# A change to a kernel

A Trainium2 kernel in raw Bass. Each change is traced through the code before it is run; then its result is given, and at the end why.

## The inputs

From the reference program:

~~~python
kernel_name = 'mk_decoder_postln_d1_seqx_r8_96b1c9'
~~~

The reference program's inputs, by name, type and shape:

~~~text
x: float32 [8, 128, 512]
ctx_1024: float32 [8, 128, 128]
mask_SxS2_ff0: float32 [128, 128]
L0_attn_attn_qkvw: float32 [512, 1536]
L0_attn_attn_qkvb: float32 [1536]
L0_attn_attn_ow: float32 [512, 512]
L0_attn_attn_ob: float32 [512]
L0_ffn_weight: float32 [512, 512]
L0_ffn_bias: float32 [512]
L0_ffn_gate_w: float32 [8, 512]
L0_ffn_in_channel_scale: float32 [8, 512]
L0_ffn_out_channel_scale: float32 [8, 512]
~~~

## The kernel

This version passes the check below. Parts that the changes do not touch are left out, as marked.

~~~python
from contextlib import ExitStack
import concourse.bass as bass
from concourse import mybir
F32 = mybir.dt.float32
F32R = mybir.dt.float32r
BF16 = mybir.dt.bfloat16
ALU = mybir.AluOpType
ACT = mybir.ActivationFunctionType
AX = mybir.AxisListType
P = 128
B = 8
GB = 2
NG = B // GB
TOK = GB * P
H = 512
KT = H // P
HEADS = 32
HD = H // HEADS
KVH = 8
HT = P // HD
E = 8
NPART = 3
SR = 6 * HD
SM = SR + NPART
VW = 32
NP = 2
EPS = 1e-5
LOWEST = -3.0e38
QBLK = 3 * H
# ... lines 30 to 54 left out
    def before(self, i, unit):
        lag = self.slot[unit][1]
        if isinstance(i, int):
            return self.count[unit, i + lag]
        base, per = self.count[unit, 1], self.count[unit, 2] - self.count[unit, 1]
        return i * per + (base + (lag - 1) * per)
    def bank(self, *name):
        return self.slot[name][0]
    def wait_full(self, eng, i, *name):
        eng.wait_ge(self.full[self.bank(*name)], self.before(i, name) + 1)
    def wait_emptied(self, eng, i, *name):
        eng.wait_ge(self.empty[self.bank(*name)], self.before(i, name) + 1)
    def wait_free(self, eng, i, *name):
        n = self.before(i, name)
        if not isinstance(n, int) or n > 0:
            eng.wait_ge(self.empty[self.bank(*name)], n)
    def is_full(self, *name):
        return self.full[self.bank(*name)], 1
    def is_empty(self, *name):
        return self.empty[self.bank(*name)], 1
NOT_IN_RING = ("xb", "lc", "n1", "n2", "n3")
ORDER_C = [("small",)] + [("swt", k) for k in range(4)]
def schedule():
    s = []
    def a(name, *idx, lag=0):
        s.append(("A", lag, name, *idx))
    def b(name, *idx):
        s.append(("B", 1, name, *idx))
# ... lines 83 to 85 left out
    b("xt", 0); b("ctx")
    a("op", 1, lag=1)
    a("q", 1)
    a("n1", 1, lag=1)
    a("v", 0)
    b("xt", 1)
    a("xb")
    a("q", 2)
    a("q", 3)
    for g in range(8):
        b("s", 0, g)
        if g == 3:
            a("v", 1)
    a("lc")
    for g in range(8):
        b("s", 1, g)
        if g == 3:
            b("mt", 0)
    beside = {
        (0, 1): lambda: b("mt", 1),
        (1, 1): lambda: b("ot", 0, 0), (1, 2): lambda: b("ot", 0, 1), (1, 3): lambda: a("mt", 0), (1, 4): lambda: b("n2", 0),
    }
    for j in range(3):
        a("s", 0, j)
    for q in range(GB):
        for j in range(HT):
            n = q * HT + j + 3
# ... lines 113 to 115 left out
            if j >= 1:
                b("pv", q, j - 1)
            if (q, j) in beside:
                beside[q, j]()
        b("pv", q, HT - 1)
    beside = {
        (0, 0): [("B", "ot", 1, 0)], (0, 1): [("B", "ot", 1, 1)], (0, 2): [("A", "mt", 1)],
        (0, 3): [("B", "n2", 1)],
        (0, 5): [("B", "cx", 0)], (0, 6): [("B", "cx", 1)], (0, 7): [("B", "rl")],
        (1, 0): [("A", "ot", 0, 0)], (1, 1): [("A", "ot", 0, 1), ("B", "rt")],
        (1, 3): [("A", "ct", 0)], (1, 4): [("B", "rr")],
        (1, 5): [("A", "op", 0)], (1, 6): [("B", "is", 0)], (1, 7): [("B", "is", 1)],
    }
# ... lines 129 to 131 left out
            if j >= 1:
                a("pv", q, j - 1)
            for th, *name in beside.get((q, j), []):
                (a if th == "A" else b)(*name)
        a("pv", q, HT - 1)
    a("n1", 0)
    b("os", 0)
    b("ff", 0)
    a("ot", 1, 0)
    a("ot", 1, 1)
    b("os", 1)
    b("ff", 1)
    b("n3", 0)
    b("n3", 1)
    return s
def first_turn():
    s = [x for x in schedule() if x[1] == 0]
    def insert(at, steps):
        k = s.index(at)
        s[k:k] = [("C", 0, *x) for x in steps]
    insert(("A", 0, "q", 0), [("small",)])
    insert(("A", 0, "q", 2), [("mask",), ("ow",)])
    insert(("A", 0, "s", 0, 0), [("sign",)])
    insert(("A", 0, "s", 1, 0), [("swt", 0), ("swt", 1)])
    insert(("A", 0, "st", 0, 0), [("swt", 2), ("swt", 3), ("scales",)])
    return s
def all_turns():
    return [(0, first_turn())] + [(t, schedule()) for t in range(1, NG)] + [(NG, [x for x in schedule() if x[1] == 1])]
def full_order(thread):
    return [tuple(x[2:]) for x in schedule() if x[0] == thread and x[2] not in NOT_IN_RING + ("pv",)]
def decoder_layer(nc, x, ctx_1024, mask, qkvw, qkvb, ow, ob, fw, fb, gate_w, in_cs, out_cs, out, scr_q, scr_k, scr_x, scr_c):
    es = ExitStack()
    with es:
        def sb(name, shape, dt):
            return es.enter_context(nc.sbuf_tensor(name, shape, dt))
        def sem(name):
            return es.enter_context(nc.semaphore(name))
# ... lines 169 to 190 left out
        xb = sb("xb", [P, GB, H], F32)
        xH = sb("xH", [P, KT, TOK], F32R)
        xL = sb("xL", [P, KT, TOK], F32R)
        qs = sb("qs", [P, HT, KT, TOK], BF16)
        ks = sb("ks", [P, HT, KT, TOK], BF16)
        qp = sb("qp", [P, NPART, KT, TOK], BF16)
        kp = sb("kp", [P, NPART, KT, TOK], BF16)
# ... lines 198 to 203 left out
        mra = sb("mra", [NPART * HEADS, GB, P], BF16)
# ... lines 205 to 208 left out
        x1 = sb("x1", [P, GB, H], F32)
        sta = sb("sta", [P, 6], F32)
        mva = sb("mva", [P, GB, 2], F32)
        rsa = sb("rsa", [P, GB, 2], F32)
        c_in = sb("c_in", [P, GB, P], F32)
        c_perm = sb("c_perm", [P, GB, P], F32)
        qx = sb("qx", [P, GB, HT, KT, P], BF16)
        kx = sb("kx", [P, KVH, TOK], BF16)
        cp = sb("cp", [P, NPART, TOK], BF16)
        rc = sb("rc", [P, TOK], F32)
        wide_b = sb("wide_b", [P, 2, H], F32)
        vx = sb("vx", [P, GB, KVH, VW], F32)
        pb = sb("pb", [P, NP, H], F32)
        nmb = sb("nmb", [P, GB, HEADS], F32)
        npb = sb("npb", [P, GB, NPART, HEADS], BF16)
        nrb = sb("nrb", [P, 2, HEADS], F32)
        mrb = sb("mrb", [NPART * HEADS, GB, P], BF16)
# ... lines 226 to 233 left out
        sl = sb("sl", [P, GB], F32)
        rl = sb("rl", [P, GB], F32)
        rt = sb("rt", [P, GB, E], F32)
        rtH = sb("rtH", [P, GB, E], F32R)
        rts = sb("rts", [P, GB, 4, E], F32)
        rT = sb("rT", [4 * E, TOK], F32R)
        osb = sb("osb", [P, H], F32)
        def at(name, shape, dt, host, skip=0):
            return nc.alloc_sbuf_tensor_at(name, shape, dt, offset=nc.lookup_mloc(host).addr + skip)
        KB = 1024
        wraw = at("wraw", [P, KT, QBLK], F32, qs)
        oraw = at("oraw", [P, KT, H], F32, qx)
        fraw = at("fraw", [P, KT, H], F32, qx, 8 * KB)
        sgn = at("sgn", [P, KT, H], BF16, kx)
        icr = at("icr", [4 * E, H], F32, pb)
        ocr = at("ocr", [4 * E, H], F32, pb, 2 * KB)
        cshi = at("cshi", [4 * E, H], F32R, wide_b)
        cslo = at("cslo", [4 * E, H], F32, wide_b, 2 * KB)
        graw = at("graw", [E, H], F32, x2)
        braw = at("braw", [2 * KT, P], F32, x2, 2 * KB)
        bperm = at("bperm", [2 * KT, P], F32, x2, 3 * KB)
# ... lines 255 to 258 left out
        bank_a = [es.enter_context(nc.psum_tensor(f"bank_a{k}", [P, H], F32)) for k in range(4)]
        bank_b = [es.enter_context(nc.psum_tensor(f"bank_b{k}", [P, H], F32)) for k in range(4)]
        turns = all_turns()
        ra = Ring("A", [sem(f"full_a{k}") for k in range(4)], [sem(f"empty_a{k}") for k in range(4)], turns)
        rb = Ring("B", [sem(f"full_b{k}") for k in range(4)], [sem(f"empty_b{k}") for k in range(4)], turns)
        def pa_bank(*name):
            return bank_a[ra.bank(*name)]
        def pb_bank(*name):
            return bank_b[rb.bank(*name)]
        ld_small, ld_mask, ld_ow, ld_fw, ld_cs = (sem(n) for n in ("ld_small", "ld_mask", "ld_ow", "ld_fw", "ld_cs"))
# ... lines 269 to 271 left out
        ow_high, ow_low, signs, masks = sem("ow_high"), sem("ow_low"), sem("signs"), sem("masks")
        scale_step, scales, ones_a, ones_b, picks = sem("scale_step"), sem("scales"), sem("ones_a"), sem("ones_b"), sem("picks")
        ident_step, ones_row, rows_a, rows_b = sem("ident_step"), sem("ones_row"), sem("rows_a"), sem("rows_b")
        x_loaded, xb_made, xh_made = sem("x_loaded"), sem("xb_made"), sem("xh_made")
        a_first, a_second, a_third = sem("a_first"), sem("a_second"), sem("a_third")
        q_stored, k_stored, q_stacked, k_stacked = sem("q_stored"), sem("k_stored"), sem("q_stacked"), sem("k_stacked")
        max_split_a, max_parts_a, max_stacked_a = sem("max_split_a"), sem("max_parts_a"), sem("max_stacked_a")
        pv_a, recip_a, ch_made = sem("pv_a"), sem("recip_a"), sem("ch_made")
        ln_a, rstd_step_a, rstd_a, x1_made = sem("ln_a"), sem("rstd_step_a"), sem("rstd_a"), sem("x1_made")
        c_loaded, c_permuted, vx_made = sem("c_loaded"), sem("c_permuted"), sem("vx_made")
        bias_permuted = sem("bias_permuted")
        b_first, b_second, b_third = sem("b_first"), sem("b_second"), sem("b_third")
        c_first, c_second, c_third = sem("c_first"), sem("c_second"), sem("c_third")
        x_stored, c_stored, x_stacked, c_stacked = sem("x_stored"), sem("c_stored"), sem("x_stacked"), sem("c_stacked")
        max_split_b, max_parts_b, max_stacked_b = sem("max_split_b"), sem("max_parts_b"), sem("max_stacked_b")
        pv_b, recip_b = sem("pv_b"), sem("recip_b")
        ln_b, rstd_step_b, rstd_b, x2_made, x2_biased = sem("ln_b"), sem("rstd_step_b"), sem("rstd_b"), sem("x2_made"), sem("x2_biased")
        top_made, exp_made, route_step, route_made = sem("top_made"), sem("exp_made"), sem("route_step"), sem("route_made")
        zh_made, zl_made, y_made, out_stored = sem("zh_made"), sem("zl_made"), sem("y_made"), sem("out_stored")
        def permuted(ap):
            return ap.rearrange("p (h d) -> p d h", d=HD)
        def by_head(ap):
            return ap.rearrange("p (m h d) -> p m h d", m=KT, d=HD)
        def tile_permuted(ap):
            return ap.rearrange("p (m d h) -> p m h d", m=KT, d=HD)
        def tokens(b):
            return slice(b * P, (b + 1) * P)
        def w_views(dst, src, kt, blk):
            to, of = dst[:, kt, blk * H:(blk + 1) * H], src[:, kt, blk * H:(blk + 1) * H]
            if blk == 2:
                return to, of
            return to.rearrange("p (m d h) -> p m d h", m=KT, d=HD), of.rearrange("p (m h d) -> p m d h", m=KT, d=HD)
        block = es.enter_context(nc.Block())
        @block.sync
        def _(sp):
            def load_x(i):
                sp.dma_start(x_in[:], x[GB * i:GB * (i + 1)].rearrange("b p f -> p b f")).then_inc(x_loaded, 16)
            def load_c(i):
                sp.dma_start(c_in[:], ctx_1024[GB * i:GB * (i + 1)].rearrange("b p f -> p b f")).then_inc(c_loaded, 16)
            def stack(dst, scratch, lows_first, done):
                n = 2 if lows_first else 0
                for row, first, last in ((0, 0, NPART), (3, n // 2, n // 2 + 2), (5, n, n + 1)):
                    src = scratch[first * HD:last * HD]
                    sp.dma_start(dst[row * HD:(row + last - first) * HD], src).then_inc(done, 16)
            load_x(0)
            wv = qkvw.rearrange("(kt p) n -> p kt n", p=P)
# ... lines 318 to 322 left out
            sp.dma_start(oraw[:], ow.rearrange("(kt p) n -> p kt n", p=P)).then_inc(ld_ow, 16)
            sp.dma_start(fraw[:], fw.rearrange("(ot p) n -> p ot n", p=P)).then_inc(ld_fw, 16)
            for t, steps in turns:
                for thread, lag, *step in steps:
                    i = ib = t - lag
                    name = step[0]
                    if thread == "B" and name == "xt":
                        b = step[1]
                        sp.wait_ge(b_third, GB * ib + b + 1)
                        part = slice(b * H, (b + 1) * H)
                        sp.dma_start(scr_x[ib].rearrange("(c d) h f -> (d h) c f", d=HD)[:, :, part],
                                     kp[:].rearrange("p c m t -> p c (m t)")[:, :, part]).then_inc(x_stored, 16)
                        sp.wait_ge(x_stored, 16 * (GB * ib + b + 1))
                        if ib > 0:
                            rb.wait_full(sp, ib - 1, "ff", 1)
                        stack(qx[:, b].rearrange("r h m t -> r h (m t)"), scr_x[ib][:, :, part], True, x_stacked)
                    elif thread == "B" and name == "ctx":
                        sp.wait_ge(c_third, ib + 1)
                        sp.dma_start(scr_c[ib].rearrange("(c d) h f -> (d h) c f", d=HD), cp[:]).then_inc(c_stored, 16)
                        sp.wait_ge(c_stored, 16 * (ib + 1))
                        stack(kx[:], scr_c[ib], False, c_stacked)
                    elif thread == "A" and step == ["q", 1]:
# ... lines 345 to 349 left out
                    elif thread == "A" and step == ["q", 3]:
                        sp.wait_ge(a_third, 4 * i + 4)
                        sp.dma_start(scr_k[i].rearrange("(c d) h f -> (d h) c f", d=HD),
                                     kp[:].rearrange("p c m t -> p c (m t)")).then_inc(k_stored, 16)
                        sp.wait_ge(k_stored, 16 * (i + 1))
                        stack(ks[:].rearrange("r h m t -> r h (m t)"), scr_k[i], False, k_stacked)
                    elif thread == "A" and name == "xb":
                        if i < NG - 1:
                            ra.wait_full(sp, i, "xt", 1)
                            sp.wait_ge(xb_made, GB * (i + 1))
                            load_x(i + 1)
                    elif name == "mt":
                        b = step[1]
                        k, src, dst, done, ring = (i, mra, qs, max_stacked_a, ra) if thread == "A" else (ib, mrb, qx, max_stacked_b, rb)
                        ring.wait_emptied(sp, k, "mt", b)
                        for c in range(NPART):
                            row = dst[SR + c:SR + c + 1, :, :, tokens(b)] if thread == "A" else dst[SR + c:SR + c + 1, b]
                            sp.dma_start(row.rearrange("r h m t -> r (h m) t"),
                                         src[c * HEADS:(c + 1) * HEADS, b, :]).then_inc(done, 16)
                    elif thread == "A" and name == "lc":
                        if i > 0:
                            rb.wait_full(sp, i - 1, "ctx")
                            sp.wait_ge(vx_made, GB * i)
                        load_c(i)
                    elif thread == "C" and name == "ow":
                        sp.wait_ge(ones_row, 1)
                        sp.wait_ge(w_low, 3 * KT)
                        sp.dma_start(ks[SR:SM].rearrange("r h m t -> r (h m) t"),
                                     one_row[:].rearrange("r (o t) -> r o t", o=1).broadcast_to([NPART, HT * KT, TOK])).then_inc(rows_a, 16)
                    elif thread == "C" and step == ["swt", 3]:
                        rb.wait_full(sp, 0, "swt", 3)
                        sp.dma_start(kx[SR:SM], one_row[:].rearrange("r (o t) -> r o t", o=1).broadcast_to([NPART, KVH, TOK])).then_inc(rows_b, 16)
                    elif thread == "B" and name == "n3":
                        b = step[1]
# ... lines 384 to 387 left out
        def _(pool):
# ... lines 389 to 404 left out
            def split_max(i, b, ring, nm, np_, nr, steps_done, parts_done):
                base = 3 * (GB * i + b)
                ring.wait_emptied(pool, i, "s", b, HT - 1)
                pool.tensor_copy(np_[:, b, 0, :], nm[:, b, :]).then_inc(steps_done, 1)
                pool.wait_ge(steps_done, base + 1)
                pool.tensor_tensor(nr[:, 0, :], nm[:, b, :], np_[:, b, 0, :], ALU.subtract).then_inc(steps_done, 1)
                pool.wait_ge(steps_done, base + 2)
                pool.tensor_copy(np_[:, b, 1, :], nr[:, 0, :]).then_inc(steps_done, 1)
                pool.wait_ge(steps_done, base + 3)
                pool.tensor_tensor(np_[:, b, 2, :], nr[:, 0, :], np_[:, b, 1, :], ALU.subtract).then_inc(parts_done, 1)
            def rstd(n, mv, rs, stats, step_done, done):
                pool.wait_ge(stats, 3 * n + 3)
                pool.tensor_scalar(rs[:, 0:1], mv[:, 1:2], EPS, None, ALU.add).then_inc(step_done, 1)
                pool.wait_ge(step_done, n + 1)
                pool.tensor_tensor(rs[:, 1:2], rs[:, 0:1], half[:, 0:1], ALU.pow).then_inc(done, 1)
            for t, steps in turns:
                for thread, lag, *step in steps:
                    i = ib = t - lag
                    name = step[0]
                    if thread == "A" and name == "xb":
# ... lines 425 to 429 left out
                        for b in range(GB):
                            pool.tensor_tensor(xb[:, b, :], x_in[:, b, :], obias[:], ALU.add).then_inc(xb_made, 1)
                    elif thread == "A" and name == "q":
                        j = step[1]
# ... lines 434 to 436 left out
                        pool.tensor_tensor(part[:, 2 * slot:2 * slot + 2, :], wide_a[:, j % 2].rearrange("p (m t) -> p m t", m=2),
                                           mid, ALU.subtract).then_inc(a_third, 1)
                    elif thread == "A" and name == "mt":
                        split_max(i, step[1], ra, nma, npa, nra, max_split_a, max_parts_a)
                    elif thread == "A" and name == "op":
                        rstd(GB * i + step[1], mva[:, step[1]], rsa[:, step[1]], ln_a, rstd_step_a, rstd_a)
                    elif thread == "B" and name == "xt":
                        u = step[1]
                        if u == 0:
                            pool.wait_ge(c_loaded, 16 * (ib + 1))
                            for b in range(GB):
                                pool.tensor_copy(c_perm[:, b, :].rearrange("p (d g) -> p d g", d=HD), permuted(c_in[:, b, :])).then_inc(c_permuted, 1)
                        pool.wait_ge(b_second, GB * ib + u + 1)
                        pool.tensor_tensor(kp[:, 0, 2 * u:2 * u + 2, :], wide_b[:, u].rearrange("p (m t) -> p m t", m=2),
                                           kp[:, 1, 2 * u:2 * u + 2, :], ALU.subtract).then_inc(b_third, 1)
                    elif thread == "B" and name == "ctx":
                        pool.wait_ge(c_second, ib + 1)
                        pool.tensor_tensor(cp[:, 2, :], rc[:], cp[:, 1, :], ALU.subtract).then_inc(c_third, 1)
                        pool.wait_ge(c_loaded, 16 * (ib + 1))
                        if ib > 0:
                            pool.wait_ge(pv_b, GB * KVH * ib)
                        for b in range(GB):
                            pool.tensor_copy(vx[:, b, :, 0:HD], c_in[:, b, :].rearrange("p (g d) -> p g d", d=HD)).then_inc(vx_made, 1)
                    elif thread == "B" and name == "mt":
                        split_max(ib, step[1], rb, nmb, npb, nrb, max_split_b, max_parts_b)
                    elif thread == "B" and name == "ot" and step[2] == 1:
                        rstd(2 * GB * ib + step[1], mvb[:, step[1]], rsb[:, step[1]], ln_b, rstd_step_b, rstd_b)
                    elif thread == "B" and step == ["cx", 1]:
                        rb.wait_full(pool, ib, "cx", 1)
# ... lines 466 to 469 left out
                    elif thread == "B" and name == "is":
                        u = step[1]
                        pool.wait_ge(zh_made, 2 * ib + u + 1)
                        pool.tensor_tensor(zL[:, 2 * u:2 * u + 2, :], zf[:, 2 * u:2 * u + 2, :],
                                           zH[:, 2 * u:2 * u + 2, :].bitcast(F32), ALU.subtract).then_inc(zl_made, 1)
                    elif thread == "B" and name == "ff":
                        rstd(2 * GB * ib + GB + step[1], mvb[:, step[1]], rsb[:, step[1]], ln_b, rstd_step_b, rstd_b)
                    elif thread == "C" and name == "ow":
                        pool.wait_ge(ow_high, KT)
                        for kt in range(KT):
                            pool.tensor_tensor(owL[:, kt, :], oraw[:, kt, :], owH[:, kt, :].bitcast(F32), ALU.subtract).then_inc(ow_low, 1)
        @block.scalar
        def _(act):
# ... lines 483 to 489 left out
            for blk in range(3):
                act.wait_ge(ld_w[blk], 16)
                for kt in range(KT):
                    act.activation(*w_views(wH, wraw, kt, blk), ACT.Copy).then_inc(w_high, 1)
            for t, steps in turns:
                for thread, lag, *step in steps:
                    i = ib = t - lag
                    name = step[0]
                    if thread == "A" and name == "xt":
                        u = step[1]
                        ra.wait_full(act, i, *step)
                        act.activation(xH[:, 2 * u:2 * u + 2, :], pa_bank(*step)[:].rearrange("p (m t) -> p m t", m=2), ACT.Copy).then_inc(xh_made, 1)
                    elif thread == "A" and name == "q":
                        j = step[1]
                        dst, slot, stored = (qp[:, 2], j, q_stored) if j < 2 else (kp[:, 0], j - 2, k_stored)
                        ra.wait_full(act, i, *step)
                        if i == 0 and j == 0:
                            rb.wait_emptied(act, 0, "small")
                        if i > 0:
                            act.wait_ge(stored, 16 * i)
                            if j >= 2:
                                act.wait_ge(x_stored, 16 * GB * i)
                        for m in range(2):
                            last = act.activation(dst[:, 2 * slot + m, :], pa_bank(*step)[:, m * TOK:(m + 1) * TOK], ACT.Identity,
                                                  bias=bqk[:, 2 * j + m:2 * j + m + 1])
                        last.then_inc(a_first, 1)
                    elif name == "st":
                        b, j = step[1:]
                        k, ring, bank, pr, pv, scale = ((i, ra, pa_bank, pa, pv_a, HD ** -0.5) if thread == "A"
                                                        else (ib, rb, pb_bank, pb, pv_b, 1.0))
                        n = (GB * k + b) * HT + j
                        ring.wait_full(act, k, *step)
                        if n >= NP:
                            act.wait_ge(pv, n - NP + 1)
                        if thread == "B" and n == 0:
                            act.wait_ge(scales, 2)
                        act.activation(pr[:, n % NP, :], bank(*step)[:], ACT.Exp, scale=scale).then_inc(*ring.is_empty(*step))
                    elif name == "pv" and step[2] % 4 == 3:
                        b, u = step[1], step[2] // 4
                        k, ring, bank, wide, pv = (i, ra, pa_bank, wide_a, pv_a) if thread == "A" else (ib, rb, pb_bank, wide_b, pv_b)
                        act.wait_ge(pv, (GB * k + b) * HT + 4 * u + 4)
                        act.activation(wide[:, u, :], bank("pv", b, u)[:], ACT.Copy).then_inc(*ring.is_empty("pv", b, u))
                    elif thread == "A" and name == "ct":
                        ra.wait_full(act, i, *step)
                        act.activation(cH[:], pa_bank(*step)[:].rearrange("p (k t) -> p k t", k=KT), ACT.Copy).then_inc(ch_made, 1)
                    elif thread == "B" and name == "xt":
                        u = step[1]
                        rb.wait_full(act, ib, *step)
                        act.wait_ge(k_stored, 16 * (ib + 1))
                        act.activation(kp[:, 2, 2 * u:2 * u + 2, :], pb_bank(*step)[:].rearrange("p (m t) -> p m t", m=2), ACT.Copy,
                                       scale=HD ** -0.5).then_inc(b_first, 1)
                    elif thread == "B" and name == "ctx":
                        rb.wait_full(act, ib, *step)
                        if ib > 0:
                            act.wait_ge(c_stored, 16 * ib)
                        act.activation(cp[:, 0, :], pb_bank(*step)[:, 0:TOK], ACT.Copy).then_inc(c_first, 1)
                    elif thread == "B" and name == "cx":
                        u = step[1]
                        rb.wait_full(act, ib, *step)
                        act.activation(x2T[:, 2 * u:2 * u + 2, :], pb_bank(*step)[:].rearrange("p (m t) -> p m t", m=2), ACT.Copy).then_inc(*rb.is_empty(*step))
                    elif thread == "B" and name == "rl":
                        rb.wait_full(act, ib, *step)
                        act.activation(lg[:], pb_bank(*step)[0:E, 0:TOK], ACT.Copy).then_inc(*rb.is_empty(*step))
                    elif thread == "B" and name == "rt":
                        act.wait_ge(top_made, ib + 1)
# ... lines 555 to 557 left out
                    elif thread == "B" and name == "rr":
                        rb.wait_full(act, ib, *step)
                        act.activation(rT[:], pb_bank(*step)[0:4 * E, 0:TOK], ACT.Copy).then_inc(*rb.is_empty(*step))
                    elif thread == "B" and name == "is":
                        u = step[1]
                        rb.wait_emptied(act, ib, *step)
                        act.activation(zH[:, 2 * u:2 * u + 2, :], zf[:, 2 * u:2 * u + 2, :], ACT.Copy).then_inc(zh_made, 1)
                    elif thread == "B" and name == "os":
                        rb.wait_full(act, ib, *step)
# ... lines 567 to 579 left out
        def _(dve):
# ... lines 581 to 588 left out
            def deviations(n, v, b):
                dve.wait_ge(ln_b, 3 * n + 1)
                dve.bn_stats(stb[:], v).then_inc(ln_b, 1)
                dve.wait_ge(ln_b, 3 * n + 2)
                dve.bn_aggr(mvb[:, b], stb[:]).then_inc(ln_b, 1)
            def normalise(n, v, b, done):
                dve.wait_ge(rstd_b, n + 1)
                dve.tensor_scalar(v, v, mvb[:, b, 0:1], rsb[:, b, 1:2], ALU.subtract, ALU.mult).then_inc(done, 1)
            for t, steps in turns:
                for thread, lag, *step in steps:
# ... lines 599 to 636 left out
                    elif thread == "A" and name == "ot":
# ... lines 638 to 640 left out
                        rd = rda[:, 16 * u:16 * u + 16].rearrange("p (s c o) -> p s c o", s=4, o=1)
                        dve.reciprocal(rd, v[:, :, :, HD:HD + 1]).then_inc(recip_a, 1)
                        dve.wait_ge(recip_a, 2 * (GB * i + b) + u + 1)
                        dve.tensor_tensor(cx[:].rearrange("p (c u s d) -> p u s c d", c=KT, u=2, d=HD)[:, u], v[:, :, :, 0:HD],
                                          rd.broadcast_to([P, 4, 4, HD]), ALU.mult).then_inc(*ra.is_empty(*step))
                    elif thread == "A" and name == "ct":
                        dve.wait_ge(ch_made, GB * i + step[1] + 1)
                        dve.tensor_tensor(cL[:], pa_bank(*step)[:].rearrange("p (k t) -> p k t", k=KT), cH[:].bitcast(F32),
                                          ALU.subtract).then_inc(*ra.is_empty(*step))
                    elif thread == "A" and name == "op":
                        b = step[1]
                        n = GB * i + b
                        ra.wait_full(dve, i, *step)
                        dve.wait_ge(xb_made, n + 1)
                        dve.tensor_tensor(tile_permuted(x1[:, b, :]), by_head(pa_bank(*step)[:]), by_head(xb[:, b, :]), ALU.add).then_inc(*ra.is_empty(*step))
                        ra.wait_emptied(dve, i, *step)
                        dve.bn_stats(sta[:], x1[:, b, :]).then_inc(ln_a, 1)
                        dve.wait_ge(ln_a, 3 * n + 1)
                        dve.bn_aggr(mva[:, b], sta[:]).then_inc(ln_a, 2)
                    elif thread == "A" and name == "n1":
                        b = step[1]
                        dve.wait_ge(rstd_a, GB * i + b + 1)
                        dve.tensor_scalar(x1[:, b, :], x1[:, b, :], mva[:, b, 0:1], rsa[:, b, 1:2], ALU.subtract, ALU.mult).then_inc(x1_made, 1)
                    elif thread == "B" and name == "xt":
                        u = step[1]
                        dve.wait_ge(b_first, 2 * ib + u + 1)
                        v = wide_b[:, u].rearrange("p (m t) -> p m t", m=2)
                        dve.scalar_tensor_tensor(wide_b[:, u], pb_bank(*step)[:], HD ** -0.5, kp[:, 2, 2 * u:2 * u + 2, :].rearrange("p m t -> p (m t)"),
                                                 ALU.mult, ALU.subtract).then_inc(*rb.is_empty(*step))
                        rb.wait_emptied(dve, ib, *step)
                        dve.tensor_copy(kp[:, 1, 2 * u:2 * u + 2, :], v).then_inc(b_second, 1)
                    elif thread == "B" and name == "ctx":
                        dve.wait_ge(c_first, ib + 1)
                        dve.tensor_tensor(rc[:], pb_bank(*step)[:, 0:TOK], cp[:, 0, :], ALU.subtract).then_inc(*rb.is_empty(*step))
                        rb.wait_emptied(dve, ib, *step)
                        dve.tensor_copy(cp[:, 1, :], rc[:]).then_inc(c_second, 1)
                    elif thread == "B" and name == "s":
                        b, g = step[1:]
# ... lines 679 to 683 left out
                        elif g == 0:
                            dve.wait_ge(b_third, GB * (ib + 1))
                        for r in range(4):
                            col = (4 * (g % 2) + r) * KT + g // 2
# ... lines 688 to 776 left out
        def _(pe):
            def three(dst, left, right, start=True):
                (lh, ll), (rh, rl_) = left, right
                pe.matmul(dst, lh, rh, start=start, stop=False)
                pe.matmul(dst, lh, rl_, start=False, stop=False)
                return pe.matmul(dst, ll, rh, start=False, stop=False)
            def project(dst, lefts, rights):
                for kt in range(KT):
                    (lh, ll), (rh, rl_) = lefts(kt), rights(kt)
                    pe.matmul(dst, lh, rh, start=kt == 0, stop=False)
                    pe.matmul(dst, lh, rl_, start=False, stop=False)
                    last = pe.matmul(dst, ll, rh, start=False, stop=kt == KT - 1)
                return last
            for t, steps in turns:
                for thread, lag, *step in steps:
# ... lines 792 to 822 left out
                    elif thread == "A" and name == "v":
# ... lines 824 to 826 left out
                        project(dst[:], lambda kt: (xH[:, kt, tokens(b)], xL[:, kt, tokens(b)]),
                                lambda kt: (wH[:, kt, 2 * H:3 * H], wL[:, kt, 2 * H:3 * H])).then_inc(*ra.is_full(*step))
                    elif thread == "A" and name == "s":
                        b, j = step[1:]
# ... lines 831 to 836 left out
                    elif name == "mt":
                        b = step[1]
                        k, ring, parts, done = (i, ra, npa, max_parts_a) if thread == "A" else (ib, rb, npb, max_parts_b)
                        if i == 0:
                            pe.wait_ge(idents, 2)
                        pe.wait_ge(done, GB * k + b + 1)
                        pe.transpose(dst[0:NPART * HEADS, 0:P // 2].bitcast(BF16), parts[:, b].rearrange("p c h -> p (c h)"), idb[:]).then_inc(*ring.is_full(*step))
                    elif thread == "A" and name == "st":
                        b, j = step[1:]
                        if j == 0:
                            pe.wait_ge(max_stacked_a, 48 * (GB * i + b + 1))
                            if i == 0:
                                pe.wait_ge(rows_a, 16)
                        for m in range(KT):
                            last = pe.matmul(dst[:, m * P:(m + 1) * P], ks[0:SM, j, m, tokens(b)], qs[0:SM, j, m, tokens(b)], start=True, stop=True)
                        last.then_inc(*ra.is_full(*step))
                    elif thread == "A" and name == "pv":
# ... lines 854 to 865 left out
                    elif name == "ot":
                        b, u = step[1:]
                        k, ring, wide = (i, ra, wide_a) if thread == "A" else (ib, rb, wide_b)
                        ring.wait_emptied(pe, k, "pv", b, u)
                        for s in range(4):
                            last = pe.transpose(dst[:, s * P:(s + 1) * P], wide[:, u, s * P:(s + 1) * P], idf[:])
                        last.then_inc(*ring.is_full(*step))
                    elif thread == "A" and name == "ct":
                        b = step[1]
                        ra.wait_emptied(pe, i, "ot", b, 0)
                        ra.wait_emptied(pe, i, "ot", b, 1)
                        for kt in range(KT):
                            last = pe.transpose(dst[:, kt * P:(kt + 1) * P], cx[:, kt * P:(kt + 1) * P], idf[:])
                        last.then_inc(*ra.is_full(*step))
                    elif thread == "A" and name == "op":
# ... lines 881 to 884 left out
                        project(dst[:], lambda kt: (cH[:, kt, :], cL[:, kt, :]),
                                lambda kt: (owH[:, kt, :], owL[:, kt, :])).then_inc(*ra.is_full(*step))
                    elif thread == "B" and name == "xt":
                        b = step[1]
# ... lines 889 to 892 left out
                    elif thread == "B" and name == "ctx":
                        pe.wait_ge(c_permuted, GB * (ib + 1))
                        for b in range(GB):
                            last = pe.transpose(dst[:, tokens(b)], c_perm[:, b, :], idf[:])
                        last.then_inc(*rb.is_full(*step))
                    elif thread == "B" and name == "s":
                        b, g = step[1:]
                        if g == 0:
                            pe.wait_ge(x_stacked, 48 * (GB * ib + b + 1))
                        if b == 0 and g == 0:
                            pe.wait_ge(c_stacked, 48 * (ib + 1))
                        for r in range(4):
                            last = pe.matmul(dst[:, r * P:(r + 1) * P], qx[0:SR, b, 4 * (g % 2) + r, g // 2, :], kx[0:SR, g, tokens(b)],
                                             start=True, stop=True)
                        last.then_inc(*rb.is_full(*step))
                    elif thread == "B" and name == "st":
                        b, g = step[1:]
                        if g == 0:
                            pe.wait_ge(max_stacked_b, 48 * (GB * ib + b + 1))
                            if ib == 0:
                                pe.wait_ge(rows_b, 16)
                                pe.wait_ge(masks, 3)
                        d4 = dst[:].rearrange("p (r t) -> p r t", r=4)
                        pe.matmul(d4, mH[:], idr[:], start=True, stop=False)
                        pe.matmul(d4, mL[:], idr[:], start=False, stop=False)
                        a = 4 * (g % 2)
                        pe.matmul(d4, kx[0:SM, g, tokens(b)], qx[0:SM, b, a:a + 4, g // 2, :], start=False, stop=True).then_inc(*rb.is_full(*step))
                    elif thread == "B" and name == "pv":
                        b, g = step[1:]
# ... lines 922 to 928 left out
                        c = g % 4
                        pe.matmul(dst[c * VW:(c + 1) * VW, :], vx[:, b, g, :], pb[:, n % NP, :], start=True, stop=True).then_inc(pv_b, 1)
                    elif thread == "B" and name == "cx":
                        u = step[1]
# ... lines 933 to 990 left out
_INS = ["x", "ctx_1024", "mask_SxS2_ff0", "L0_attn_attn_qkvw", "L0_attn_attn_qkvb", "L0_attn_attn_ow", "L0_attn_attn_ob",
        "L0_ffn_weight", "L0_ffn_bias", "L0_ffn_gate_w", "L0_ffn_in_channel_scale", "L0_ffn_out_channel_scale"]
def kernel(**inputs):
# ... lines 994 to 999 left out
    for name in _INS:
        a = _np.ascontiguousarray(inputs[name])
        arrays[f"in_{name}_dram"] = a
        args.append(nc.dram_tensor(f"in_{name}_dram", a.shape, _mybir.dt.from_np(a.dtype), kind="ExternalInput").ap())
    args.append(nc.dram_tensor("out_0_dram", (B, P, H), F32, kind="ExternalOutput").ap())
    for name, heads, cols in (("scr_q", HT, KT * TOK), ("scr_k", HT, KT * TOK), ("scr_x", HT, KT * TOK), ("scr_c", KVH, TOK)):
        args.append(nc.dram_tensor(name, (NG, NPART * HD, heads, cols), BF16, kind="Internal").ap())
# ... lines 1007 to 1010 left out
~~~

## The check

Each version is built for the chip and then run in the instruction-level simulator with its race detector on. The run must end, and the outputs must be finite and agree with the reference within bounds. A version can fail by a data race, a semaphore race, a deadlock, NaN or inf, wrong values, a read of memory that it has not written, or a refusal by the build. The simulator fills memory that was never written with NaN and refuses most reads of bytes that still belong to an earlier tile. The race detector takes semaphore waits and drains, with what follows from them, as order. Queue order serves between TensorE's matmuls and transposes, except in the row-tile case below; on another engine it does not order a compute instruction's write after an earlier compute instruction's read, whatever the distance. It also counts as data races, when nothing orders them, two engines on one PSUM bank and 32-partition quadrant, reads included; two matmuls from different row tiles of one tiling mode into one bank and quadrant; and two Pool instructions in which different Q7 cores both read or both write the same 16 partitions, the cores being counted from each operand's start partition. A wait on an engine's compute instruction covers its earlier compute instructions. Most reads of SBUF or PSUM bytes last written under another tensor's name are refused, padding included.

## Change 1, to the kernel above

~~~diff
--- before.py
+++ after.py
@@ -72,7 +72,7 @@
         return self.full[self.bank(*name)], 1
     def is_empty(self, *name):
         return self.empty[self.bank(*name)], 1
-NOT_IN_RING = ("xb", "lc", "n1", "n2", "n3")
+NOT_IN_RING = ("xb", "lc", "cp", "n1", "n2", "n3")
 ORDER_C = [("small",)] + [("swt", k) for k in range(4)]
 def schedule():
     s = []
@@ -89,9 +89,9 @@
     a("n1", 1, lag=1)
     a("v", 0)
     b("xt", 1)
-    a("xb")
     a("q", 2)
     a("q", 3)
+    a("xb")
     for g in range(8):
         b("s", 0, g)
         if g == 3:
@@ -103,7 +103,8 @@
             b("mt", 0)
     beside = {
         (0, 1): lambda: b("mt", 1),
-        (1, 1): lambda: b("ot", 0, 0), (1, 2): lambda: b("ot", 0, 1), (1, 3): lambda: a("mt", 0), (1, 4): lambda: b("n2", 0),
+        (0, 7): lambda: a("mt", 0),
+        (1, 1): lambda: b("ot", 0, 0), (1, 2): lambda: b("ot", 0, 1), (1, 4): lambda: b("n2", 0), (1, 7): lambda: a("mt", 1),
     }
     for j in range(3):
         a("s", 0, j)
@@ -119,7 +120,7 @@
                 beside[q, j]()
         b("pv", q, HT - 1)
     beside = {
-        (0, 0): [("B", "ot", 1, 0)], (0, 1): [("B", "ot", 1, 1)], (0, 2): [("A", "mt", 1)],
+        (0, 0): [("B", "ot", 1, 0)], (0, 1): [("B", "ot", 1, 1)],
         (0, 3): [("B", "n2", 1)],
         (0, 5): [("B", "cx", 0)], (0, 6): [("B", "cx", 1)], (0, 7): [("B", "rl")],
         (1, 0): [("A", "ot", 0, 0)], (1, 1): [("A", "ot", 0, 1), ("B", "rt")],
@@ -135,6 +136,7 @@
                 (a if th == "A" else b)(*name)
         a("pv", q, HT - 1)
     a("n1", 0)
+    a("cp")
     b("os", 0)
     b("ff", 0)
     a("ot", 1, 0)
@@ -212,10 +214,10 @@
         rsa = sb("rsa", [P, GB, 2], F32)
         c_in = sb("c_in", [P, GB, P], F32)
         c_perm = sb("c_perm", [P, GB, P], F32)
+        xp = sb("xp", [P, NPART, GB * KT * P], BF16)
         qx = sb("qx", [P, GB, HT, KT, P], BF16)
         kx = sb("kx", [P, KVH, TOK], BF16)
         cp = sb("cp", [P, NPART, TOK], BF16)
-        rc = sb("rc", [P, TOK], F32)
         wide_b = sb("wide_b", [P, 2, H], F32)
         vx = sb("vx", [P, GB, KVH, VW], F32)
         pb = sb("pb", [P, NP, H], F32)
@@ -237,7 +239,6 @@
         rtH = sb("rtH", [P, GB, E], F32R)
         rts = sb("rts", [P, GB, 4, E], F32)
         rT = sb("rT", [4 * E, TOK], F32R)
-        osb = sb("osb", [P, H], F32)
         def at(name, shape, dt, host, skip=0):
             return nc.alloc_sbuf_tensor_at(name, shape, dt, offset=nc.lookup_mloc(host).addr + skip)
         KB = 1024
@@ -245,6 +246,8 @@
         oraw = at("oraw", [P, KT, H], F32, qx)
         fraw = at("fraw", [P, KT, H], F32, qx, 8 * KB)
         sgn = at("sgn", [P, KT, H], BF16, kx)
+        rc = at("rc", [P, TOK], F32, pb, 2 * KB)
+        osb = at("osb", [P, H], F32, pb)
         icr = at("icr", [4 * E, H], F32, pb)
         ocr = at("ocr", [4 * E, H], F32, pb, 2 * KB)
         cshi = at("cshi", [4 * E, H], F32R, wide_b)
@@ -331,7 +334,7 @@
                         sp.wait_ge(b_third, GB * ib + b + 1)
                         part = slice(b * H, (b + 1) * H)
                         sp.dma_start(scr_x[ib].rearrange("(c d) h f -> (d h) c f", d=HD)[:, :, part],
-                                     kp[:].rearrange("p c m t -> p c (m t)")[:, :, part]).then_inc(x_stored, 16)
+                                     xp[:, :, part]).then_inc(x_stored, 16)
                         sp.wait_ge(x_stored, 16 * (GB * ib + b + 1))
                         if ib > 0:
                             rb.wait_full(sp, ib - 1, "ff", 1)
@@ -368,7 +371,7 @@
                                          src[c * HEADS:(c + 1) * HEADS, b, :]).then_inc(done, 16)
                     elif thread == "A" and name == "lc":
                         if i > 0:
-                            rb.wait_full(sp, i - 1, "ctx")
+                            sp.wait_ge(c_permuted, GB * i)
                             sp.wait_ge(vx_made, GB * i)
                         load_c(i)
                     elif thread == "C" and name == "ow":
@@ -442,20 +445,21 @@
                         rstd(GB * i + step[1], mva[:, step[1]], rsa[:, step[1]], ln_a, rstd_step_a, rstd_a)
                     elif thread == "B" and name == "xt":
                         u = step[1]
-                        if u == 0:
-                            pool.wait_ge(c_loaded, 16 * (ib + 1))
-                            for b in range(GB):
-                                pool.tensor_copy(c_perm[:, b, :].rearrange("p (d g) -> p d g", d=HD), permuted(c_in[:, b, :])).then_inc(c_permuted, 1)
                         pool.wait_ge(b_second, GB * ib + u + 1)
-                        pool.tensor_tensor(kp[:, 0, 2 * u:2 * u + 2, :], wide_b[:, u].rearrange("p (m t) -> p m t", m=2),
-                                           kp[:, 1, 2 * u:2 * u + 2, :], ALU.subtract).then_inc(b_third, 1)
+                        own = slice(u * H, (u + 1) * H)
+                        pool.tensor_tensor(xp[:, 0, own], wide_b[:, u], xp[:, 1, own], ALU.subtract).then_inc(b_third, 1)
                     elif thread == "B" and name == "ctx":
                         pool.wait_ge(c_second, ib + 1)
                         pool.tensor_tensor(cp[:, 2, :], rc[:], cp[:, 1, :], ALU.subtract).then_inc(c_third, 1)
-                        pool.wait_ge(c_loaded, 16 * (ib + 1))
-                        if ib > 0:
-                            pool.wait_ge(pv_b, GB * KVH * ib)
+                    elif thread == "A" and name == "cp":
+                        pool.wait_ge(c_loaded, 16 * (i + 1))
+                        if i == 0:
+                            pool.wait_ge(ones_b, 1)
+                        else:
+                            rb.wait_full(pool, i - 1, "ctx")
+                            pool.wait_ge(pv_b, GB * KVH * i)
                         for b in range(GB):
+                            pool.tensor_copy(c_perm[:, b, :].rearrange("p (d g) -> p d g", d=HD), permuted(c_in[:, b, :])).then_inc(c_permuted, 1)
                             pool.tensor_copy(vx[:, b, :, 0:HD], c_in[:, b, :].rearrange("p (g d) -> p g d", d=HD)).then_inc(vx_made, 1)
                     elif thread == "B" and name == "mt":
                         split_max(ib, step[1], rb, nmb, npb, nrb, max_split_b, max_parts_b)
@@ -507,8 +511,6 @@
                             rb.wait_emptied(act, 0, "small")
                         if i > 0:
                             act.wait_ge(stored, 16 * i)
-                            if j >= 2:
-                                act.wait_ge(x_stored, 16 * GB * i)
                         for m in range(2):
                             last = act.activation(dst[:, 2 * slot + m, :], pa_bank(*step)[:, m * TOK:(m + 1) * TOK], ACT.Identity,
                                                   bias=bqk[:, 2 * j + m:2 * j + m + 1])
@@ -535,8 +537,9 @@
                     elif thread == "B" and name == "xt":
                         u = step[1]
                         rb.wait_full(act, ib, *step)
-                        act.wait_ge(k_stored, 16 * (ib + 1))
-                        act.activation(kp[:, 2, 2 * u:2 * u + 2, :], pb_bank(*step)[:].rearrange("p (m t) -> p m t", m=2), ACT.Copy,
+                        if ib > 0:
+                            act.wait_ge(x_stored, 16 * (GB * (ib - 1) + u + 1))
+                        act.activation(xp[:, 2, u * H:(u + 1) * H], pb_bank(*step)[:], ACT.Copy,
                                        scale=HD ** -0.5).then_inc(b_first, 1)
                     elif thread == "B" and name == "ctx":
                         rb.wait_full(act, ib, *step)
@@ -664,11 +667,10 @@
                     elif thread == "B" and name == "xt":
                         u = step[1]
                         dve.wait_ge(b_first, 2 * ib + u + 1)
-                        v = wide_b[:, u].rearrange("p (m t) -> p m t", m=2)
-                        dve.scalar_tensor_tensor(wide_b[:, u], pb_bank(*step)[:], HD ** -0.5, kp[:, 2, 2 * u:2 * u + 2, :].rearrange("p m t -> p (m t)"),
+                        dve.scalar_tensor_tensor(wide_b[:, u], pb_bank(*step)[:], HD ** -0.5, xp[:, 2, u * H:(u + 1) * H],
                                                  ALU.mult, ALU.subtract).then_inc(*rb.is_empty(*step))
                         rb.wait_emptied(dve, ib, *step)
-                        dve.tensor_copy(kp[:, 1, 2 * u:2 * u + 2, :], v).then_inc(b_second, 1)
+                        dve.tensor_copy(xp[:, 1, u * H:(u + 1) * H], wide_b[:, u]).then_inc(b_second, 1)
                     elif thread == "B" and name == "ctx":
                         dve.wait_ge(c_first, ib + 1)
                         dve.tensor_tensor(rc[:], pb_bank(*step)[:, 0:TOK], cp[:, 0, :], ALU.subtract).then_inc(*rb.is_empty(*step))
~~~

### Trace

1. The hunks in order.
- `NOT_IN_RING` gains "cp", so the new step takes no PSUM bank.
- `a("xb")` moves behind `a("q", 3)`; this touches `xb`, `x_in`, `xb_made` and `load_x`.
- `a("mt", 0)` moves to B block (0, 7); `a("mt", 1)` moves to B block (1, 7). Ring A order changes.
- `("A", "mt", 1)` leaves the second `beside`.
- `a("cp")` is added after `a("n1", 0)`.
- New `xp` [P, 3, 1024] BF16; `rc` loses its own space.
- `osb` loses its own space.
- `rc` is placed at `pb` + 2 KB and `osb` at `pb` + 0.
- SP: the `scr_x` store reads `xp` instead of `kp`.
- SP "lc": waits on `c_permuted >= GB * i` instead of ring B "ctx" full.
- Pool: B "xt" uses `xp`; the `c_perm` and `vx` copies move to A "cp".
- ACT A "q": the `x_stored` wait is dropped.
- ACT B "xt": writes `xp[:, 2]`, waits on `x_stored`, no longer on `k_stored`.
- DVE B "xt": uses `xp`.

2. Space. Per partition `xp` adds 3 × 1024 × 2 = 6144 bytes, `rc` frees 1024 and `osb` frees 2048, so the net is +3072 bytes. The total cannot be formed because several allocations are left out. `pb` is 2 × 512 × 4 = 4096 bytes. `osb` covers bytes 0 to 2047, exactly `pb[:, 0]`; `rc` covers 2048 to 3071, half of `pb[:, 1]`. Both are in bounds and 4-byte aligned.

3. `xp` indices and reuse. With TOK = 256, the old `kp[:, c, 2u:2u+2, :]` flattened to columns 512u to 512u+511, the same as `u * H:(u + 1) * H`, so values are unchanged. The chain is ACT part 2 (`b_first`), DVE part 1 (`b_second`), Pool part 0 (`b_third`), SP store, so all three parts are written before the read. For reuse, ACT waits on `x_stored >= 16 * (GB * (ib - 1) + u + 1)`: 16 for ib = 1, u = 0; 32 for ib = 1, u = 1; 96 for ib = 3, u = 1. These are the previous group's store of the same half. SP waits for each store before the next, so the counts are unambiguous. DVE and Pool follow through `b_first` and `b_second`. Closed.

4. Dropped waits on `kp`. B no longer writes or reads `kp`, and `act.wait_ge(stored, 16 * i)` still guards A's store. `k_stored` may also have ordered `wide_b` reuse: the PE "ot" transpose reads `wide_b[:, u]` in group ib−1, and ACT's `rb.wait_full(act, ib, "xt", u)` waits on a later PE instruction, which covers it.

5. "cp". It is issued late in turn i, after "lc" of turn i, so `c_loaded >= 16 * (i + 1)` can be met: 16 at i = 0, 64 at i = 3. PE B "ctx" of group i runs in turn i+1 and needs `c_permuted >= 2(i + 1)`, which "cp" i supplies. `c_perm` overwrite is guarded by `rb.wait_full(pool, i - 1, "ctx")`; `vx` overwrite by `pv_b >= 16 i`, all B "pv" of group i−1, issued earlier in turn i. "lc" i waits on `c_permuted` and `vx_made` at 2i, both produced in turn i−1. `c_perm` and `vx` are different tensors, and all operands start at partition 0. No cycle appears here.

6. Can the earlier "mt" deadlock? Pool's `split_max` waits for "s" b, 7 to be emptied. The issue index is `n = q * HT + j + 3`; its use sits in left-out lines of `schedule`. By the index alone, n = 7 falls at (0, 4) and n = 15 at (1, 4), both ahead of (0, 7) and (1, 7). The ring counts come from `__init__`, which is left out. The shared `nra` is written by "mt" 1 after the wait for "s" 1, 7; Pool's last read of it is in "mt" 0, and what orders the two is not printed. The printed lines show no cycle.

7. `rc` over `pb[:, 1]`: is ACT's write of `pb[:, 1]` ordered after Pool's read of `rc`? DVE writes `rc` and reads it back, Pool reads it and increments `c_third`. SP waits on `c_third`, stores, stacks (`c_stacked`); PE B "s" waits on `c_stacked`; ACT B "st" waits on a later PE instruction. That direction closes. The other direction: DVE's write of `rc` in group ib against PE "pv" reads of `pb` in group ib−1. DVE waits on `c_first`, ACT waited on PE "ctx" full, which follows those matmuls on PE. Closed for ib ≥ 1. ACT's last "st" write precedes its `c_first` instruction.

8. `rc` at ib = 0 overlaps `ocr` (partitions 0 to 31, bytes 2048 to 4095). `ocr` is consumed by C "scales" in turn 0; its lines are left out. The passing code guards `pb` with `act.wait_ge(scales, 2)` at the first B "st". DVE's `rc` write carries no such wait. Readers on DVE or Pool may be covered through PE chains: "ctx" waits on `c_permuted`, now made by Pool after its turn-0 work. This stays open.

9. `osb` over `pb[:, 0]`. The ACT B "os" step begins with `rb.wait_full(act, ib, *step)`; the remaining lines, and the readers of `osb`, are left out. A write after that wait follows all B "pv" reads on PE, so it is ordered after `pb` reads. In the next group ACT's first B "st" (n = 16, slot 0) waits on `ring.wait_full` and `pv_b >= 15`. Is that after the last reader of `osb`? A PE or DVE reader feeding "ff" 1 is covered: SP waits `rb.wait_full(sp, ib - 1, "ff", 1)` before stacking `qx`, and PE "s" waits on `x_stacked`. DVE "n3" of ib−1 precedes DVE's emptying of "xt" and "s" of ib, on which PE's later bank use depends. An engine reader is therefore covered by a printed chain. Whether the output DMA reads `osb` cannot be seen; only that case would be unordered.

10. Moved "xb". SP now issues `load_x(i + 1)` after the k store, with waits on "xt" 1 full and `xb_made`, both still produced earlier or alongside. Pool's `xb` write comes later than before, which only relaxes its reuse against DVE "op" 1 of group i−1; DVE "op" waits on `xb_made`. Closed.

11. Weighing. No printed line gives a certain fault. The possible ones are a race of `rc` with `ocr` at ib = 0, a race on `osb`, and a space refusal from 3072 more bytes, each resting on unseen lines. The riskiest new access is DVE's write of `rc` into `pb`; `dve.wait_ge(c_first, ib + 1)` and `pe.wait_ge(c_stacked, 48 * (ib + 1))` close it on both sides against `pb`. The forecast is a pass, with a data race the likeliest alternative.

Verdict before the run: it passes the check (chance of passing: 57 in 100).

### Result

The version failed with a semaphore race.

~~~text
SemaphoreRace: SP (I-101) increments semaphore 155:max_stacked_a from 48 to 64 and is not ordered after PE (I-2895)'s wait for it >= 48, which can be met by SP (I-97) (incremented it to 16), SP (I-98) (incremented it to 32), SP (I-99) (incremented it to 48) and also by SP (I-98) (incremented it to 32), SP (I-99) (incremented it to 48) and this update: on hardware the wait may pass after either.
~~~

## Trying a fix

The message says that PE's wait for `max_stacked_a >= 48` can count an increment of the wrong DMA. `st` 0, 0 needs the three rows of `mt` 0 (SP I-97 to I-99, 3 * 16 = 48). SP I-101 is a row of `mt` 1, and two rows of `mt` 0 plus that one also make 48. Formerly `mt` 1 stood at (0, 2) of the second `beside`, so its transpose, and SP's emptied wait behind it, followed PE's wait. The hunk with `(1, 7): lambda: a("mt", 1)` puts that transpose first. A repair can order the second set after the first 48. A wait on SP does so and leaves the early `mt` steps in place. Thread B's printed `mt` 1 still likely follows its first `st`, whose schedule line is left out.

~~~diff
--- before.py
+++ after.py
@@ -366,4 +366,6 @@
                         k, src, dst, done, ring = (i, mra, qs, max_stacked_a, ra) if thread == "A" else (ib, mrb, qx, max_stacked_b, rb)
                         ring.wait_emptied(sp, k, "mt", b)
+                        if thread == "A" and b > 0:
+                            sp.wait_ge(max_stacked_a, 48 * (GB * k + b))
                         for c in range(NPART):
                             row = dst[SR + c:SR + c + 1, :, :, tokens(b)] if thread == "A" else dst[SR + c:SR + c + 1, b]
~~~

Before `mt` 1 of group k SP waits for 48 * (2k + 1): 48, 144, 240, 336. Those counts come from DMAs already issued, so the wait adds no cycle, and each `mt` 1 increment follows the increments that PE's first wait counts. The next group's `mt` 0 still follows PE's wait for `st` 1, 0. No space changes. The risk is a second fault that this one hid, in `rc` against `ocr` or in `osb`, whose lines are partly left out. Chance of passing: 73 in 100.

The patched version passed the check.

The pass confirms that, with SP's wait in place, the 48 counted for `st` 0, 0 can come only from `mt` 0; the patched version was not run on a chip. It cures the fault. It gives up the overlap of the two `mt` sets' row DMAs in a group. `x_stacked` also takes two stacks with no printed wait on it between them. The check reports nothing there, and the text does not settle what orders the two.

## Why change 1 failed

An increment that a wait did not count is safe when it is ordered after that wait or after the increments counted. The message shows the rule, and the Trainium skill, "DMA: Bandwidth & Descriptors", agrees: completion is not FIFO per issuing engine. Before the change PE's queue order and SP's `ring.wait_emptied(sp, k, "mt", b)` gave the first kind. The line of `schedule` that issues A's `st` is left out, so the place of `st` 0, 0 before (0, 2) is inferred from the lines around it. A chip could therefore read a stale max row of `qs` (not run).

The trace in hindsight. Step 6 asked only "Can the earlier "mt" deadlock?" and closed with "The printed lines show no cycle." It followed Pool's waits and never visited SP's "mt" DMAs or `pe.wait_ge(max_stacked_a, 48 * (GB * i + b + 1))`. So it never checked whether the first 48 counts could come only from b = 0. Step 1 recorded the move without listing `max_stacked_a`.

Step 6 was also wrong that what orders the two uses of `nra` "is not printed": `pool.wait_ge(steps_done, base + 1)` waits on a later Pool instruction, which covers the earlier read.

Step 11's "No printed line gives a certain fault" passed over this one: the new place of `a("mt", 1)`, SP's `.then_inc(done, 16)` and PE's wait are all printed, the place of `st` 0, 0 can be inferred, and none of the faults it listed was this one.

The numbers of steps 2, 3, 5 and 9 recount correctly. The `rc` and `osb` overlays suspected in steps 8 and 9 remain in the patched version, in which the check found no fault; it was not run on a chip.

To carry over. When a schedule step that issues DMAs moves, list the semaphores it increments and check, for every wait for a lower count on them, that the moved increments are ordered after that wait or after the increments that it counts. If neither holds, the issuer can wait for the earlier counts before the new DMAs, or each in-flight buffer can have its own semaphore.
